# A change to a kernel

A Trainium2 kernel in raw Bass. Each change is traced through the code before it is run; then its result is given, and at the end why.

## The inputs

From the reference program:

~~~python
kernel_name = 'mk_cond_resid_d2_seqx_r8_4d8286'
_drawn_inputs = setup_inputs
def setup_inputs(seed: int=0):
    np.random.seed(seed)
    _w = jnp.asarray
    def _rec_inputs():
        import jax
        import jax.numpy as jnp
        _rk = jax.random.key(seed)
        x = -0.000125 + 0.9999 * jax.random.normal(jax.random.fold_in(_rk, 1), (64, 32, 512), jnp.float32)
        _lenS = 32 - jax.random.randint(jax.random.fold_in(_rk, 7), (64,), 0, max(1, 32 // 4) + 1, jnp.int32)
        _lenS2 = 32 - jax.random.randint(jax.random.fold_in(_rk, 8), (64,), 0, max(1, 32 // 4) + 1, jnp.int32)
        itok_B_3_7 = jax.random.randint(jax.random.fold_in(_rk, 11), (64,), 3, 8, jnp.int32)
        itok_B_0_15 = jax.random.randint(jax.random.fold_in(_rk, 12), (64,), 0, 16, jnp.int32)
        return (x, itok_B_3_7, itok_B_0_15)
    x, itok_B_3_7, itok_B_0_15 = _rec_inputs()
    def _L0_cond_setup():
        import jax, jax.numpy as jnp
        import numpy as np
        MAX_LORAS, OUT, IN = (8, 512, 512)
        B, S = (4, 256)
        key = jax.random.key(seed)
        k1, k2, k3 = jax.random.split(key, 3)
        x = jax.random.normal(k1, (B, S, IN), dtype=jnp.float32)
        weight = jax.random.normal(k2, (MAX_LORAS, OUT, IN), dtype=jnp.float32) * 0.02
        adapter_ids = jax.random.randint(k3, (B,), 0, MAX_LORAS, dtype=jnp.int32)
        return {'x': x, 'weight': weight, 'adapter_ids': adapter_ids}
    _L0_cond_all = _L0_cond_setup()
    _L0_cond_in = {k: v for k, v in _L0_cond_all.items() if k in ('weight',)}
    del _L0_cond_all
    def _L1_cond_setup():
        import jax, jax.numpy as jnp
        import numpy as np
        B, C, T = (64, 32, 512)
        S, D = (16, 32)
        key = jax.random.key(seed)
        k1, k2, k3 = jax.random.split(key, 3)
        x = jax.random.normal(k1, (B, C, T), dtype=jnp.float32)
        condition = jax.random.randint(k2, (B,), 0, S, dtype=jnp.int64)
        bound = float(np.sqrt(6.0 / C))
        weights = jax.random.uniform(k3, (S, C, D), dtype=jnp.float32, minval=-bound, maxval=bound)
        return {'x': x, 'condition': condition, 'weights': weights}
    _L1_cond_all = _L1_cond_setup()
    _L1_cond_in = {k: v for k, v in _L1_cond_all.items() if k in ('weights',)}
    del _L1_cond_all
    return {'x': x, 'itok_B_3_7': itok_B_3_7, 'itok_B_0_15': itok_B_0_15, 'L0_cond_weight': _L0_cond_in['weight'], 'L1_cond_weights': _L1_cond_in['weights']}
def setup_inputs(seed=0):
    import zlib
    import numpy as np
    out = dict(_drawn_inputs(seed))
    spreads = {}
    factors = {}
    for name, (base, spread) in spreads.items():
        noise = np.random.default_rng([zlib.crc32(name.encode()), seed]).standard_normal(out[name].shape)
        drawn = base * np.exp(spread * noise) if base else spread * noise
        out[name] = jnp.asarray(drawn.astype(out[name].dtype))
    for name, factor in factors.items():
        out[name] = (out[name] * factor).astype(out[name].dtype)
    return out
~~~

## The kernel

This version passes the check below. Lines that stand in the diff are not repeated here, as marked.

~~~python
from contextlib import ExitStack
import concourse.bass as bass
# ... lines 3 to 8 stand in the diff
ALU = mybir.AluOpType
AX = mybir.AxisListType
P = 128
BATCH, CH, STEPS = 64, 32, 512
ADAPTERS, CONDS = 8, 16
ROWS = BATCH * CH
SLOTS = P // CH
# ... lines 16 to 55 stand in the diff
        def sb(name, shape, dt=F32):
            return ctx.enter_context(nc.sbuf_tensor(name, shape, dt))
        def sem(name):
            return ctx.enter_context(nc.semaphore(name))
        w_raw = sb("w_raw", [P, RAW_BUFS, CHUNKS * STEPS])
        w_hi = sb("w_hi", [P, ADAPTERS, CHUNKS * STEPS], F32R)
        w_lo = sb("w_lo", [P, ADAPTERS, CHUNKS * STEPS], F32R)
        x_tile = sb("x_tile", [P, 2, STEPS])
        w1_rows = sb("w1_rows", [P, 2, CH])
        w1_eye = sb("w1_eye", [P, 2, CH])
        block = sb("block", [P, 2, P])
        u_hi = sb("u_hi", [P, 2, CHUNKS * P], F32R)
        u_lo = sb("u_lo", [P, 2, CHUNKS * P], F32R)
# ... lines 69 to 106 stand in the diff
        rows_zeroed = sem("rows_zeroed")
        table_step = sem("table_step")
# ... lines 109 to 115 stand in the diff
        eye_added = sem("eye_added")
        w_hi_ready = sem("w_hi_ready")
        w_split = sem("w_split")
        w1_eye_ready = sem("w1_eye_ready")
        block_ready = sem("block_ready")
        u_ready = sem("u_ready")
        u_hi_ready = sem("u_hi_ready")
        u_split = sem("u_split")
        z_ready = sem("z_ready")
        z_copied = sem("z_copied")
        z_stored = [sem(f"z_stored{i}") for i in range(2)]
        def const_of(start, width, rows=P):
            return cst[0:rows, start:start + width]
# ... lines 129 to 177 stand in the diff
                    w1_rows[:, t % 2, :], None, w1,
                    bass.IndirectOffsetOnAxis(ap=w1_index[:, t:t + 1], axis=0),
                    bounds_check=CONDS * CH - 1, oob_is_err=False).then_inc(w1_landed[t % 2], 16)
            def scatter(t):
                pool.wait_ge(z_copied, t + 1)
                nc.gpsimd.indirect_dma_start(
# ... lines 184 to 224 stand in the diff
                    z_out(t - 1, 1 - parity)
                u_high(t + 1, 1 - parity)
# ... lines 227 to 317 stand in the diff
                v.tensor_tensor(w1_eye[:, parity, :], w1_rows[:, parity, :], const_of(C_BLOCK, CH),
                                ALU.add).then_inc(w1_eye_ready, 1)
                dve.wait_ge(w1_eye_ready, t + 1)
                if not isinstance(t, int) or t >= 2:
                    dve.wait_ge(u_ready, t - 1)
                shape = [P, SLOTS, CH]
                v.tensor_tensor(block[:, parity, :].rearrange("p (j d) -> p j d", d=CH),
                                w1_eye[:, parity, :].unsqueeze(1).broadcast_to(shape),
                                const_of(C_MASK, SLOTS).unsqueeze(2).broadcast_to(shape),
                                ALU.mult).then_inc(block_ready, 1)
            def u_low(t, parity):
                dve.wait_ge(u_hi_ready, t + 1)
                if not isinstance(t, int) or t >= 2:
# ... lines 331 to 375 stand in the diff
                if not isinstance(t, int) or t >= 2:
                    pe.wait_ge(u_split, t - 1)
                for c in range(CHUNKS):
                    last = nc.tensor.matmul(u_ps[parity][:, c * P:(c + 1) * P],
# ... lines 380 to 408 stand in the diff
    x = np.ascontiguousarray(x)
    id0, id1 = np.asarray(itok_B_3_7), np.asarray(itok_B_0_15)
    ids = np.concatenate([id0[:, None], id1[:, None], np.broadcast_to(id0[None, :], (BATCH, BATCH))], axis=1)
    w0 = np.asarray(L0_cond_weight).transpose(0, 2, 1).reshape(ADAPTERS, CHUNKS, P, STEPS).transpose(0, 2, 1, 3)
    arrays = {
        "x": x.reshape(ROWS, STEPS),
        "ids": np.ascontiguousarray(ids),
        "w0": np.ascontiguousarray(w0).reshape(ADAPTERS, P, CHUNKS * STEPS),
        "w1": np.ascontiguousarray(np.asarray(L1_cond_weights).reshape(CONDS * CH, CH)),
        "const": constants(),
    }
    nc = bacc.Bacc("TRN2", target_bir_lowering=False, num_devices=1)
    args = {n: nc.dram_tensor(n, a.shape, mybir.dt.from_np(a.dtype), kind="ExternalInput").ap()
            for n, a in arrays.items()}
    out = nc.dram_tensor("out", (ROWS, STEPS), F32, kind="ExternalOutput").ap()
    build(nc, out=out, **args)
    done = run_bass_kernel_spmd(nc, [arrays], core_ids=[0])
    return done.results[0]["out"].reshape(BATCH, CH, STEPS)
~~~

## The check

Each version is built for the chip and then run in the instruction-level simulator with its race detector on. The run must end, and the outputs must be finite and agree with the reference within bounds. A version can fail by a data race, a semaphore race, a deadlock, NaN or inf, wrong values, a read of memory that it has not written, or a refusal by the build. The simulator fills memory that was never written with NaN and refuses most reads of bytes that still belong to an earlier tile.

## Change 1, to the kernel above

~~~diff
--- before.py
+++ after.py
@@ -3,6 +3,7 @@
 import numpy as np
 from concourse import mybir
 F32 = mybir.dt.float32
+BF16 = mybir.dt.bfloat16
 F32R = mybir.dt.float32r
 I32 = mybir.dt.int32
 U32 = mybir.dt.uint32
@@ -16,40 +17,30 @@
 CHUNKS = STEPS // P
 MIN_TILES = BATCH // SLOTS
 MAX_TILES = (BATCH + ADAPTERS * (SLOTS - 1)) // SLOTS
-PAIRS = MAX_TILES // 2
-MIN_PAIRS = MIN_TILES // 2
-LISTED = MAX_TILES + 2
 RAW_BUFS = 4
-C_IDENT = 0
-C_CHMASK = C_IDENT + P
-C_MASK = C_CHMASK + SLOTS
-C_XROW = C_MASK + SLOTS
+C_SLOT = 0
+C_BEFORE = C_SLOT + MAX_TILES * SLOTS
+C_XROW = C_BEFORE + BATCH
 C_WROW = C_XROW + 1
-C_BLOCK = C_WROW + 1
-C_SLOT = C_BLOCK + CH
-C_BATCH = C_SLOT + LISTED * SLOTS
-C_BEFORE = C_BATCH + P
-C_ONES = C_BEFORE + BATCH
-C_END = C_ONES + P
+C_IDENT = C_WROW + 1
+C_MASK = C_IDENT + P
+C_BLOCK = C_MASK + SLOTS
+C_END = C_BLOCK + CH
 M_USED = 0
 M_N_USED = M_USED + ADAPTERS
-M_N_PAIRS = M_N_USED + 1
-M_PLACE = M_N_PAIRS + 1
-M_END = M_PLACE + LISTED
+M_N_TILES = M_N_USED + 1
+M_PLACE = M_N_TILES + 1
+M_END = M_PLACE + MAX_TILES
 def constants():
     c = np.zeros((P, C_END), np.float32)
     row = np.arange(P)
-    c[:, C_IDENT:C_IDENT + P] = np.eye(P)
-    slot = row[:, None] // CH == np.arange(SLOTS)
-    c[:, C_CHMASK:C_CHMASK + SLOTS] = slot * CH
-    c[:, C_MASK:C_MASK + SLOTS] = slot
+    c[:, C_SLOT:C_BEFORE] = np.arange(MAX_TILES * SLOTS)
+    c[:, C_BEFORE:C_XROW] = np.arange(BATCH) < row[:, None]
     c[:, C_XROW] = ROWS + row % CH
     c[:, C_WROW] = row % CH
-    c[:, C_BLOCK:C_BLOCK + CH] = row[:, None] % CH == np.arange(CH)
-    c[:, C_SLOT:C_BATCH] = np.arange(LISTED * SLOTS)
-    c[:, C_BATCH:C_BEFORE] = row[:, None] - BATCH
-    c[:, C_BEFORE:C_ONES] = np.arange(BATCH) < row[:, None]
-    c[:, C_ONES:C_END] = 1.0
+    c[:, C_IDENT:C_MASK] = np.eye(P)
+    c[:, C_MASK:C_BLOCK] = row[:, None] // CH == np.arange(SLOTS)
+    c[:, C_BLOCK:C_END] = row[:, None] % CH == np.arange(CH)
     return c
 def build(nc, x, ids, w0, w1, const, out):
     with ExitStack() as ctx:
@@ -69,38 +60,37 @@
         z_tile = sb("z_tile", [P, 2, STEPS])
         cst = sb("cst", [P, C_END])
         idt = sb("idt", [BATCH, 2 + BATCH], I32)
-        idf = sb("idf", [BATCH, 2])
-        onehot = sb("onehot", [BATCH, ADAPTERS])
+        ones = sb("ones", [BATCH, P], BF16)
+        ones_row = sb("ones_row", [P, ADAPTERS])
+        onehot = sb("onehot", [BATCH, ADAPTERS], BF16)
+        below = sb("below", [BATCH, ADAPTERS])
         same_before = sb("same_before", [BATCH, BATCH])
         rank = sb("rank", [BATCH, 1])
-        id1_wide = sb("id1_wide", [BATCH, P])
-        tiles_i = sb("tiles_i", [P, ADAPTERS], I32)
-        tiles_s = sb("tiles_s", [P, ADAPTERS], I32)
-        tiles = sb("tiles", [P, ADAPTERS])
-        tiles_end = sb("tiles_end", [P, ADAPTERS])
-        tiles_from = sb("tiles_from", [P, ADAPTERS])
-        present = sb("present", [P, ADAPTERS])
-        places_end = sb("places_end", [P, ADAPTERS])
-        places = sb("places", [P, ADAPTERS])
-        named = sb("named", [P, ADAPTERS])
+        batch_at = sb("batch_at", [BATCH, SLOTS, P], BF16)
+        cond_at = sb("cond_at", [BATCH, SLOTS, P], BF16)
+        tiles = sb("tiles", [P, ADAPTERS], I32)
+        tiles_end = sb("tiles_end", [1, ADAPTERS])
+        present = sb("present", [1, ADAPTERS])
+        places_end = sb("places_end", [1, ADAPTERS])
+        named = sb("named", [1, ADAPTERS])
         at_place = sb("at_place", [1, ADAPTERS, ADAPTERS])
         base_terms = sb("base_terms", [BATCH, ADAPTERS])
         base = sb("base", [BATCH, 1])
-        in_slot = sb("in_slot", [BATCH, LISTED * SLOTS])
-        picked = sb("picked", [P, 2 * LISTED, SLOTS])
-        picked_sum = sb("picked_sum", [P, 2 * LISTED])
-        x_index = sb("x_index", [P, LISTED], U32)
-        w1_index = sb("w1_index", [P, LISTED], U32)
+        in_slot = sb("in_slot", [BATCH, MAX_TILES * SLOTS], BF16)
+        x_index = sb("x_index", [P, MAX_TILES], U32)
+        w1_index = sb("w1_index", [P, MAX_TILES], U32)
         last_tile = sb("last_tile", [1, 1])
-        tile_no = sb("tile_no", [1, LISTED])
-        ended = sb("ended", [1, LISTED, ADAPTERS])
-        half_i = sb("half_i", [1, 1], I32)
+        tile_no = sb("tile_no", [1, MAX_TILES])
+        ended = sb("ended", [1, MAX_TILES, ADAPTERS])
         meta = sb("meta", [1, M_END], I32)
         counts_ps = ctx.enter_context(nc.psum_tensor("counts_ps", [P, ADAPTERS], F32))
-        slots_ps = ctx.enter_context(nc.psum_tensor("slots_ps", [P, 2 * LISTED * SLOTS], F32))
+        batch_ps = ctx.enter_context(nc.psum_tensor("batch_ps", [P, MAX_TILES], F32))
+        cond_ps = ctx.enter_context(nc.psum_tensor("cond_ps", [P, MAX_TILES], F32))
         u_ps = [ctx.enter_context(nc.psum_tensor(f"u_ps{i}", [P, CHUNKS * P], F32)) for i in range(2)]
         z_ps = [ctx.enter_context(nc.psum_tensor(f"z_ps{i}", [P, STEPS], F32)) for i in range(2)]
         tables_landed = sem("tables_landed")
+        rest_landed = sem("rest_landed")
+        chunk_landed = [sem(f"chunk_landed{i}") for i in range(CHUNKS)]
         raw_landed = [sem(f"raw_landed{i}") for i in range(RAW_BUFS)]
         x_landed = [sem(f"x_landed{i}") for i in range(2)]
         w1_landed = [sem(f"w1_landed{i}") for i in range(2)]
@@ -109,7 +99,12 @@
         onehot_ready = sem("onehot_ready")
         counts_ready = sem("counts_ready")
         in_slot_ready = sem("in_slot_ready")
-        slots_ready = sem("slots_ready")
+        batch_ready = sem("batch_ready")
+        cond_ready = sem("cond_ready")
+        zeroed = sem("zeroed")
+        cond_zeroed = sem("cond_zeroed")
+        batch_at_ready = sem("batch_at_ready")
+        cond_at_ready = sem("cond_at_ready")
         used_ready = sem("used_ready")
         index_ready = sem("index_ready")
         meta_ready = sem("meta_ready")
@@ -129,49 +124,59 @@
         def entry(eng, at, largest, least=0):
             return eng.value_load(meta[0:1, at:at + 1] if isinstance(at, int) else meta[0:1, bass.ds(at, 1)],
                                   min_val=least, max_val=largest)
-        def optional_pairs(eng, n_pairs, pair, last=None):
-            def from_pair(i):
-                if i == PAIRS:
-                    if last:
-                        last(i)
-                    return
-                with eng.If(n_pairs > i):
-                    pair(i)
-                    from_pair(i + 1)
-                if last:
-                    with eng.Else():
-                        last(i)
-            from_pair(MIN_PAIRS)
-        SPLIT_PAIRS = (ADAPTERS - 2) // 2
+        SPLIT_TILES = ADAPTERS - 2
+        def split_count(k):
+            return CHUNKS + k
+        def slot_rows(at):
+            rows = at[:].rearrange("b j (i c) -> b (j i) c", c=CH)
+            return rows[:, 0:SLOTS * SLOTS:SLOTS + 1, :]
+        def loop_start(t):
+            assert t % 2 == 0
+            return t // 2
         prog = ctx.enter_context(nc.Block())
         @prog.sync
         def _(sp):
+            sp.dma_start(cst[:, 0:C_IDENT], const[:, 0:C_IDENT]).then_inc(tables_landed, 16)
             sp.dma_start(idt[:], ids).then_inc(tables_landed, 16)
-            sp.dma_start(cst[:], const).then_inc(tables_landed, 16)
+            sp.dma_start(cst[:, C_IDENT:C_END], const[:, C_IDENT:C_END]).then_inc(rest_landed, 16)
             sp.wait_ge(used_ready, 1)
+            which = entry(sp, M_USED, ADAPTERS - 1)
+            for c in range(CHUNKS):
+                sp.dma_start(w_raw[:, 0, c * STEPS:(c + 1) * STEPS],
+                             w0[bass.ds(which, 1), :, c * STEPS:(c + 1) * STEPS].rearrange("a p n -> p (a n)")
+                             ).then_inc(chunk_landed[c], 16)
             n_used = entry(sp, M_N_USED, ADAPTERS, 1)
             def load_from(k):
                 with sp.If(n_used > k):
                     if k >= RAW_BUFS:
-                        sp.wait_ge(w_split, k - RAW_BUFS + 1)
+                        sp.wait_ge(w_split, split_count(k - RAW_BUFS))
+                    for parity in range(2):
+                        sp.wait_ge(x_landed[parity], 16 * ((k - parity) // 2 + 1))
                     which = entry(sp, M_USED + k, ADAPTERS - 1)
                     sp.dma_start(w_raw[:, k % RAW_BUFS, :],
                                  w0[bass.ds(which, 1)].rearrange("a p n -> p (a n)")
                                  ).then_inc(raw_landed[k % RAW_BUFS], 16)
                     if k + 1 < ADAPTERS:
                         load_from(k + 1)
-            load_from(0)
+            load_from(1)
         @prog.gpsimd
         def _(pool):
+            nc.gpsimd.memset(batch_at[:], 0.0).then_inc(zeroed, 1)
+            nc.gpsimd.memset(ones[:], 1.0)
+            pool.wait_ge(zeroed, 1)
+            nc.gpsimd.iota(slot_rows(batch_at), pattern=[[0, SLOTS], [0, CH]], base=-BATCH,
+                           channel_multiplier=1,
+                           allow_small_or_imprecise_dtypes=True).then_inc(batch_at_ready, 1)
             nc.gpsimd.memset(x_tile[:], 0.0).then_inc(rows_zeroed, 1)
             pool.wait_ge(rows_zeroed, 1)
-            def gather(t):
+            def gather_x(t):
                 if t >= 2:
                     pool.wait_ge(u_ready, t - 1)
                 nc.gpsimd.indirect_dma_start(
                     x_tile[:, t % 2, :], None, x,
                     bass.IndirectOffsetOnAxis(ap=x_index[:, t:t + 1], axis=0),
                     bounds_check=ROWS - 1, oob_is_err=False).then_inc(x_landed[t % 2], 16)
+            def gather_w1(t):
                 if t >= 2:
                     pool.wait_ge(w1_eye_ready, t - 1)
                 nc.gpsimd.indirect_dma_start(
@@ -184,41 +189,56 @@
                     out, bass.IndirectOffsetOnAxis(ap=x_index[:, t:t + 1], axis=0),
                     z_tile[:, t % 2, :], None,
                     bounds_check=ROWS - 1, oob_is_err=False).then_inc(z_stored[t % 2], 16)
-            def pair(i):
-                for t in (2 * i, 2 * i + 1):
-                    gather(t + 2)
-                    if t >= 1:
-                        scatter(t - 1)
+            def finish(tiles):
+                scatter(tiles - 2)
+                scatter(tiles - 1)
+                for parity in range(2):
+                    pool.wait_ge(z_stored[parity], 16 * ((tiles + 1 - parity) // 2))
+            def ahead(t):
+                gather_x(t + 2)
+                gather_w1(t + 2)
+                if t >= 1:
+                    scatter(t - 1)
+            def from_tile(t):
+                if t + 2 == MAX_TILES:
+                    scatter(t - 1)
+                    finish(MAX_TILES)
+                    return
+                with pool.If(n_tiles > t + 2):
+                    ahead(t)
+                    from_tile(t + 1)
+                with pool.Else():
+                    scatter(t - 1)
+                    finish(t + 2)
             pool.wait_ge(index_ready, 1)
-            gather(0)
-            gather(1)
-            for i in range(MIN_PAIRS):
-                pair(i)
+            gather_x(0)
+            pool.wait_ge(index_ready, 2)
+            gather_w1(0)
+            gather_x(1)
+            gather_w1(1)
+            for t in range(MIN_TILES - 2):
+                ahead(t)
             pool.wait_ge(meta_ready, 1)
-            n_pairs = entry(pool, M_N_PAIRS, PAIRS, MIN_PAIRS)
-            def last(i):
-                scatter(2 * i - 1)
-                for parity in range(2):
-                    pool.wait_ge(z_stored[parity], 16 * i)
-                    pool.wait_ge(x_landed[parity], 16 * (i + 1))
-                    pool.wait_ge(w1_landed[parity], 16 * (i + 1))
-            optional_pairs(pool, n_pairs, pair, last)
+            n_tiles = entry(pool, M_N_TILES, MAX_TILES, MIN_TILES)
+            from_tile(MIN_TILES - 2)
         @prog.scalar
         def _(act):
+            act.wait_ge(cond_zeroed, 1)
+            act.wait_ge(tables_landed, 32)
+            nc.scalar.copy(slot_rows(cond_at),
+                           idt[:, 1:2].unsqueeze(2).broadcast_to([BATCH, SLOTS, CH])).then_inc(cond_at_ready, 1)
             def weight_hi(k):
-                act.wait_ge(eye_added, k + 1)
+                act.wait_ge(eye_added, split_count(k))
                 nc.scalar.copy(w_hi[:, k, :], w_raw[:, k % RAW_BUFS, :]).then_inc(w_hi_ready, 1)
             def u_high(t, parity):
                 act.wait_ge(u_ready, t + 1)
                 nc.scalar.copy(u_hi[:, parity, :], u_ps[parity][:]).then_inc(u_hi_ready, 1)
             def z_out(t, parity):
                 act.wait_ge(z_ready, t + 1)
-                uses = (t - parity) // 2 if isinstance(t, int) else (t - parity) * 8
-                if isinstance(t, int):
-                    if t >= 2:
-                        act.wait_ge(z_stored[parity], 16 * uses)
-                else:
-                    act.wait_ge(z_stored[parity], uses)
+                if not isinstance(t, int):
+                    act.wait_ge(z_stored[parity], (t - parity) * 8)
+                elif t >= 2:
+                    act.wait_ge(z_stored[parity], 16 * (t // 2))
                 nc.scalar.copy(z_tile[:, parity, :], z_ps[parity][:]).then_inc(z_copied, 1)
             def half(t, parity, k=None):
                 if not isinstance(t, int) or t >= 1:
@@ -227,91 +247,120 @@
                 if k is not None:
                     with act.If(n_used > k):
                         weight_hi(k)
-            def pair(i, k=None):
-                half(2 * i, 0, k)
-                half(2 * i + 1, 1, None if k is None else k + 1)
-            weight_hi(0)
+            def from_tile(t):
+                if t + 1 == MAX_TILES:
+                    z_out(t - 1, (t - 1) % 2)
+                    z_out(t, t % 2)
+                    return
+                with act.If(n_tiles > t + 1):
+                    half(t, t % 2)
+                    from_tile(t + 1)
+                with act.Else():
+                    z_out(t - 1, (t - 1) % 2)
+                    z_out(t, t % 2)
+            for c in range(CHUNKS):
+                act.wait_ge(eye_added, c + 1)
+                at = slice(c * STEPS, (c + 1) * STEPS)
+                nc.scalar.copy(w_hi[:, 0, at], w_raw[:, 0, at]).then_inc(w_hi_ready, 1)
+            u_high(0, 0)
             act.wait_ge(meta_ready, 1)
             n_used = entry(act, M_N_USED, ADAPTERS, 1)
-            n_pairs = entry(act, M_N_PAIRS, PAIRS, MIN_PAIRS)
-            u_high(0, 0)
+            n_tiles = entry(act, M_N_TILES, MAX_TILES, MIN_TILES)
             with act.If(n_used > 1):
                 weight_hi(1)
-            for i in range(SPLIT_PAIRS):
-                pair(i, 2 * i + 2)
-            with act.Fori(SPLIT_PAIRS, MIN_PAIRS) as i:
-                pair(i)
-            optional_pairs(act, n_pairs, pair, lambda pairs: z_out(2 * pairs - 1, 1))
+            for t in range(SPLIT_TILES):
+                half(t, t % 2, t + 2)
+            with act.Fori(loop_start(SPLIT_TILES), loop_start(MIN_TILES - 2)) as i:
+                half(2 * i, 0)
+                half(2 * i + 1, 1)
+            half(MIN_TILES - 2, 0)
+            from_tile(MIN_TILES - 1)
         @prog.vector
         def _(dve):
-            steps = [0]
-            def link(ins):
-                steps[0] += 1
+            marked = [0]
+            def mark(ins):
+                marked[0] += 1
                 ins.then_inc(table_step, 1)
-                dve.wait_ge(table_step, steps[0])
+                return marked[0]
+            def after(step):
+                dve.wait_ge(table_step, step)
             v = nc.vector
+            v.memset(cond_at[:], 0.0).then_inc(cond_zeroed, 1)
+            ones_set = mark(v.memset(ones_row[:], 1.0))
             dve.wait_ge(tables_landed, 32)
-            link(v.tensor_copy(idf[:], idt[:, 0:2]))
-            v.tensor_scalar(onehot[:], const_of(C_SLOT, ADAPTERS, BATCH), idf[:, 0:1], None,
-                            ALU.is_equal).then_inc(onehot_ready, 1)
-            link(v.scalar_tensor_tensor(same_before[:], idt[:, 2:2 + BATCH], idf[:, 0:1],
-                                        const_of(C_BEFORE, BATCH, BATCH), ALU.is_equal, ALU.mult,
-                                        accum_out=rank[:]))
-            link(v.tensor_scalar(id1_wide[:], const_of(C_ONES, P, BATCH), idf[:, 1:2], None, ALU.mult))
+            adapter_no = const_of(C_SLOT, ADAPTERS, BATCH)
+            v.tensor_scalar(onehot[:], adapter_no, idt[:, 0:1], None, ALU.is_equal).then_inc(onehot_ready, 1)
+            mark(v.tensor_scalar(below[:], adapter_no, idt[:, 0:1], None, ALU.is_lt))
+            ranked = mark(v.scalar_tensor_tensor(same_before[:], idt[:, 2:2 + BATCH], idt[:, 0:1],
+                                                 const_of(C_BEFORE, BATCH, BATCH), ALU.is_equal, ALU.mult,
+                                                 accum_out=rank[:]))
             dve.wait_ge(counts_ready, 1)
-            link(v.tensor_scalar(tiles_i[:], counts_ps[:], float(SLOTS - 1), None, ALU.add))
-            link(v.tensor_scalar(tiles_s[:], tiles_i[:], SLOTS.bit_length() - 1, None, ALU.logical_shift_right))
-            link(v.tensor_copy(tiles[:], tiles_s[:]))
-            link(v.tensor_scalar(present[:], tiles[:], 1.0, None, ALU.min))
-            link(v.tensor_tensor_scan(places_end[:], const_of(C_ONES, ADAPTERS), present[:], 0.0,
-                                      ALU.mult, ALU.add))
-            link(v.tensor_tensor(places[:], places_end[:], present[:], ALU.subtract))
-            link(v.tensor_tensor(named[:], present[:], const_of(C_SLOT, ADAPTERS), ALU.mult))
+            tiled = mark(v.tensor_scalar(tiles[:], counts_ps[:], 1.0 / SLOTS, 0.5 - 0.5 / SLOTS,
+                                         ALU.mult, ALU.add))
+            seen = mark(v.tensor_scalar(present[:], counts_ps[0:1, :], 0.0, None, ALU.is_gt))
+            after(tiled)
+            based = mark(v.scalar_tensor_tensor(base_terms[:], tiles[0:BATCH, :], float(SLOTS), below[:],
+                                                ALU.mult, ALU.mult, accum_out=base[:]))
+            after(seen)
+            placed = mark(v.tensor_tensor_scan(places_end[:], ones_row[0:1, :], present[:], 0.0,
+                                               ALU.mult, ALU.add))
+            after(based)
+            v.tensor_scalar(in_slot[:], const_of(C_SLOT, MAX_TILES * SLOTS, BATCH), rank[:], base[:],
+                            ALU.subtract, ALU.is_equal).then_inc(in_slot_ready, 1)
+            naming = mark(v.tensor_tensor(named[:], present[:], const_of(C_SLOT, ADAPTERS, 1), ALU.mult))
             sq = [1, ADAPTERS, ADAPTERS]
-            link(v.tensor_tensor(at_place[:],
-                                 const_of(C_SLOT, ADAPTERS, 1).unsqueeze(2).broadcast_to(sq),
-                                 places[0:1, :].unsqueeze(1).broadcast_to(sq), ALU.is_equal))
-            link(v.tensor_tensor(at_place[:], at_place[:],
-                                 named[0:1, :].unsqueeze(1).broadcast_to(sq), ALU.mult))
+            after(placed)
+            matched = mark(v.tensor_tensor(at_place[:],
+                                           const_of(C_SLOT + 1, ADAPTERS, 1).unsqueeze(2).broadcast_to(sq),
+                                           places_end[:].unsqueeze(1).broadcast_to(sq), ALU.is_equal))
+            tiled_to = mark(v.tensor_tensor_scan(tiles_end[:], ones_row[0:1, :], tiles[0:1, :], 0.0,
+                                                 ALU.mult, ALU.add))
+            after(matched)
+            matched = mark(v.tensor_tensor(at_place[:], at_place[:],
+                                           named[:].unsqueeze(1).broadcast_to(sq), ALU.mult))
+            dve.wait_ge(batch_ready, 1)
+            v.tensor_scalar(x_index[:], batch_ps[:], float(CH), const_of(C_XROW, 1), ALU.mult,
+                            ALU.add).then_inc(index_ready, 1)
+            after(matched)
             with nc.allow_low_precision(reason="small whole numbers"):
-                link(v.tensor_reduce(meta[:, M_USED:M_USED + ADAPTERS], at_place[:], AX.X, ALU.add))
-            v.tensor_copy(meta[:, M_N_USED:M_N_USED + 1],
-                          places_end[0:1, ADAPTERS - 1:ADAPTERS]).then_inc(used_ready, 1)
-            link(v.tensor_tensor_scan(tiles_end[:], const_of(C_ONES, ADAPTERS), tiles[:], 0.0,
-                                      ALU.mult, ALU.add))
-            link(v.tensor_tensor(tiles_from[:], tiles_end[:], tiles[:], ALU.subtract))
-            link(v.scalar_tensor_tensor(base_terms[:], tiles_from[0:BATCH, :], float(SLOTS), onehot[:],
-                                        ALU.mult, ALU.mult, accum_out=base[:]))
-            v.tensor_scalar(in_slot[:], const_of(C_SLOT, LISTED * SLOTS, BATCH), rank[:], base[:],
-                            ALU.subtract, ALU.is_equal).then_inc(in_slot_ready, 1)
-            dve.wait_ge(slots_ready, 1)
-            full = [P, 2 * LISTED, SLOTS]
-            link(v.tensor_tensor(picked[:], slots_ps[:].rearrange("p (t j) -> p t j", j=SLOTS),
-                                 const_of(C_CHMASK, SLOTS).unsqueeze(1).broadcast_to(full), ALU.mult))
-            link(v.tensor_reduce(picked_sum[:], picked[:], AX.X, ALU.add))
-            link(v.tensor_scalar(x_index[:], picked_sum[:, 0:LISTED], const_of(C_XROW, 1), None, ALU.add))
-            v.tensor_scalar(w1_index[:], picked_sum[:, LISTED:2 * LISTED], const_of(C_WROW, 1), None,
+                v.tensor_reduce(meta[:, M_USED:M_USED + ADAPTERS], at_place[:], AX.X,
+                                ALU.add).then_inc(used_ready, 1)
+            dve.wait_ge(cond_ready, 1)
+            v.tensor_scalar(w1_index[:], cond_ps[:], float(CH), const_of(C_WROW, 1), ALU.mult,
                             ALU.add).then_inc(index_ready, 1)
-            link(v.tensor_scalar(last_tile[:], tiles_end[0:1, ADAPTERS - 1:ADAPTERS], -1.0, None, ALU.add))
-            link(v.tensor_scalar(tile_no[:], const_of(C_SLOT, LISTED, 1), last_tile[:], None, ALU.min))
-            wide = [1, LISTED, ADAPTERS]
-            link(v.tensor_tensor(ended[:], tiles_end[0:1, :].unsqueeze(1).broadcast_to(wide),
-                                 tile_no[:].unsqueeze(2).broadcast_to(wide), ALU.is_le))
-            link(v.tensor_tensor(ended[:], ended[:], present[0:1, :].unsqueeze(1).broadcast_to(wide),
-                                 ALU.mult))
+            after(tiled_to)
+            lasting = mark(v.tensor_scalar(last_tile[:], tiles_end[:, ADAPTERS - 1:ADAPTERS], -1.0, None,
+                                           ALU.add))
+            mark(v.tensor_copy(meta[:, M_N_TILES:M_N_TILES + 1], tiles_end[:, ADAPTERS - 1:ADAPTERS]))
+            mark(v.tensor_copy(meta[:, M_N_USED:M_N_USED + 1], places_end[:, ADAPTERS - 1:ADAPTERS]))
+            after(lasting)
+            after(mark(v.tensor_scalar(tile_no[:], const_of(C_SLOT, MAX_TILES, 1), last_tile[:], None, ALU.min)))
+            wide = [1, MAX_TILES, ADAPTERS]
+            after(mark(v.tensor_tensor(ended[:], tiles_end[:].unsqueeze(1).broadcast_to(wide),
+                                       tile_no[:].unsqueeze(2).broadcast_to(wide), ALU.is_le)))
+            after(mark(v.tensor_tensor(ended[:], ended[:], present[:].unsqueeze(1).broadcast_to(wide),
+                                       ALU.mult)))
             with nc.allow_low_precision(reason="small whole numbers"):
-                link(v.tensor_reduce(meta[:, M_PLACE:M_PLACE + LISTED], ended[:], AX.X, ALU.add))
-            link(v.tensor_scalar(half_i[:], tiles_end[0:1, ADAPTERS - 1:ADAPTERS], 1.0, None, ALU.add))
-            v.tensor_scalar(meta[:, M_N_PAIRS:M_N_PAIRS + 1], half_i[:], 1, None,
-                            ALU.logical_shift_right).then_inc(meta_ready, 1)
-            def add_eye(k):
-                dve.wait_ge(raw_landed[k % RAW_BUFS], 16 * (k // RAW_BUFS + 1))
-                diag = w_raw[:, k % RAW_BUFS, :].rearrange("p (m c) -> p m c", c=P)[:, 0:CHUNKS * CHUNKS:CHUNKS + 1, :]
-                v.tensor_tensor(diag, diag, const_of(C_IDENT, P).unsqueeze(1).broadcast_to([P, CHUNKS, P]),
+                v.tensor_reduce(meta[:, M_PLACE:M_PLACE + MAX_TILES], ended[:], AX.X,
+                                ALU.add).then_inc(meta_ready, 1)
+            def diag_blocks(k, chunks):
+                blocks = w_raw[:, k % RAW_BUFS, :].rearrange("p (m c) -> p m c", c=P)
+                return blocks[:, chunks.start * (CHUNKS + 1):(chunks.stop - 1) * (CHUNKS + 1) + 1:CHUNKS + 1, :]
+            def add_eye(k, chunks=range(CHUNKS)):
+                diag = diag_blocks(k, chunks)
+                v.tensor_tensor(diag, diag, const_of(C_IDENT, P).unsqueeze(1).broadcast_to([P, len(chunks), P]),
                                 ALU.add).then_inc(eye_added, 1)
+            def weight_eye(k):
+                dve.wait_ge(raw_landed[k % RAW_BUFS], 16 * (k // RAW_BUFS if k % RAW_BUFS == 0 else k // RAW_BUFS + 1))
+                add_eye(k)
             def weight_lo(k):
-                dve.wait_ge(w_hi_ready, k + 1)
+                dve.wait_ge(w_hi_ready, split_count(k))
                 v.tensor_tensor(w_lo[:, k, :], w_raw[:, k % RAW_BUFS, :], w_hi[:, k, :].bitcast(F32),
+                                ALU.subtract).then_inc(w_split, 1)
+            def chunk_lo(c):
+                dve.wait_ge(w_hi_ready, c + 1)
+                at = slice(c * STEPS, (c + 1) * STEPS)
+                v.tensor_tensor(w_lo[:, 0, at], w_raw[:, 0, at], w_hi[:, 0, at].bitcast(F32),
                                 ALU.subtract).then_inc(w_split, 1)
             def diagonal(t, parity):
                 dve.wait_ge(w1_landed[parity], 16 * (t // 2 + 1) if isinstance(t, int) else (t - parity) * 8 + 16)
@@ -331,45 +380,62 @@
                     dve.wait_ge(z_ready, t - 1)
                 v.tensor_tensor(u_lo[:, parity, :], u_ps[parity][:], u_hi[:, parity, :].bitcast(F32),
                                 ALU.subtract).then_inc(u_split, 1)
-            def half(t, parity, k=None):
-                if k is None:
-                    diagonal(t + 2, parity)
-                    u_low(t + 1, 1 - parity)
+            def half(t, parity):
+                u_low(t + 1, 1 - parity)
+                diagonal(t + 2, parity)
+            def from_tile(t):
+                if t + 2 == MAX_TILES:
+                    u_low(t + 1, (t + 1) % 2)
                     return
-                with dve.If(n_used > k):
-                    add_eye(k)
-                diagonal(t + 2, parity)
-                u_low(t + 1, 1 - parity)
-                with dve.If(n_used > k):
-                    weight_lo(k)
-            def pair(i, k=None):
-                half(2 * i, 0, k)
-                half(2 * i + 1, 1, None if k is None else k + 1)
+                with dve.If(n_tiles > t + 2):
+                    half(t, t % 2)
+                    from_tile(t + 1)
+                with dve.Else():
+                    u_low(t + 1, (t + 1) % 2)
+            dve.wait_ge(rest_landed, 16)
+            for c in range(CHUNKS):
+                dve.wait_ge(chunk_landed[c], 16)
+                add_eye(0, range(c, c + 1))
+                if c == CHUNKS - 2:
+                    diagonal(0, 0)
+                if c >= 1:
+                    chunk_lo(c - 1)
+            chunk_lo(CHUNKS - 1)
+            u_low(0, 0)
+            diagonal(1, 1)
             dve.wait_ge(meta_ready, 1)
             n_used = entry(dve, M_N_USED, ADAPTERS, 1)
-            n_pairs = entry(dve, M_N_PAIRS, PAIRS, MIN_PAIRS)
-            diagonal(0, 0)
-            add_eye(0)
-            diagonal(1, 1)
-            weight_lo(0)
-            u_low(0, 0)
+            n_tiles = entry(dve, M_N_TILES, MAX_TILES, MIN_TILES)
             with dve.If(n_used > 1):
-                add_eye(1)
-                weight_lo(1)
-            for i in range(SPLIT_PAIRS):
-                pair(i, 2 * i + 2)
-            with dve.Fori(SPLIT_PAIRS, MIN_PAIRS) as i:
-                pair(i)
-            optional_pairs(dve, n_pairs, pair)
+                weight_eye(1)
+            for t in range(SPLIT_TILES + 1):
+                half(t, t % 2)
+                with dve.If(n_used > t + 1):
+                    weight_lo(t + 1)
+                    if t + 2 < ADAPTERS:
+                        with dve.If(n_used > t + 2):
+                            weight_eye(t + 2)
+            half(SPLIT_TILES + 1, (SPLIT_TILES + 1) % 2)
+            with dve.Fori(loop_start(SPLIT_TILES + 2), loop_start(MIN_TILES - 2)) as i:
+                half(2 * i, 0)
+                half(2 * i + 1, 1)
+            from_tile(MIN_TILES - 2)
         @prog.tensor
         def _(pe):
-            pe.wait_ge(tables_landed, 32)
+            pe.wait_ge(batch_at_ready, 1)
             pe.wait_ge(onehot_ready, 1)
-            nc.tensor.matmul(counts_ps[:], const_of(C_ONES, P, BATCH), onehot[:]).then_inc(counts_ready, 1)
+            nc.tensor.matmul(counts_ps[:], ones[:], onehot[:]).then_inc(counts_ready, 1)
             pe.wait_ge(in_slot_ready, 1)
-            n = LISTED * SLOTS
-            nc.tensor.matmul(slots_ps[:, 0:n], const_of(C_BATCH, P, BATCH), in_slot[:])
-            nc.tensor.matmul(slots_ps[:, n:2 * n], id1_wide[:], in_slot[:]).then_inc(slots_ready, 1)
+            slot_of = in_slot[:].rearrange("b (t j) -> b j t", j=SLOTS)
+            for j in range(SLOTS):
+                last = nc.tensor.matmul(batch_ps[:], batch_at[:, j, :], slot_of[:, j, :],
+                                        start=(j == 0), stop=(j == SLOTS - 1))
+            last.then_inc(batch_ready, 1)
+            pe.wait_ge(cond_at_ready, 1)
+            for j in range(SLOTS):
+                last = nc.tensor.matmul(cond_ps[:], cond_at[:, j, :], slot_of[:, j, :],
+                                        start=(j == 0), stop=(j == SLOTS - 1))
+            last.then_inc(cond_ready, 1)
             def stage1(t, parity):
                 pe.wait_ge(x_landed[parity], 16 * (t // 2 + 1) if isinstance(t, int) else (t - parity) * 8 + 16)
                 pe.wait_ge(block_ready, t + 1)
@@ -380,29 +446,47 @@
                                             x_tile[:, parity, c * P:(c + 1) * P], block[:, parity, :])
                 last.then_inc(u_ready, 1)
             def stage2(t, parity):
-                place = entry(pe, M_PLACE + t, ADAPTERS - 1)
+                if isinstance(t, int) and t == 0:
+                    place = None
+                else:
+                    place = entry(pe, M_PLACE + t, ADAPTERS - 1)
                 pe.wait_ge(u_split, t + 1)
-                pe.wait_ge(w_split, place + 1)
+                if place is not None:
+                    pe.wait_ge(w_split, place + split_count(0))
                 if not isinstance(t, int) or t >= 2:
                     pe.wait_ge(z_copied, t - 1)
-                passes = [(u, w, c) for c in range(CHUNKS) for u, w in ((u_hi, w_hi), (u_hi, w_lo), (u_lo, w_hi))]
-                for n, (u, w, c) in enumerate(passes):
-                    last = nc.tensor.matmul(z_ps[parity][:], u[:, parity, c * P:(c + 1) * P],
-                                            w[:, bass.ds(place, 1), c * STEPS:(c + 1) * STEPS],
-                                            start=(n == 0), stop=(n == len(passes) - 1))
+                for c in range(CHUNKS):
+                    if place is None:
+                        pe.wait_ge(w_split, c + 1)
+                    for n, (u, w) in enumerate(((u_hi, w_hi), (u_hi, w_lo), (u_lo, w_hi))):
+                        at = slice(c * STEPS, (c + 1) * STEPS)
+                        last = nc.tensor.matmul(z_ps[parity][:], u[:, parity, c * P:(c + 1) * P],
+                                                w[:, 0, at] if place is None else w[:, bass.ds(place, 1), at],
+                                                start=(c == 0 and n == 0), stop=(c == CHUNKS - 1 and n == 2))
                 last.then_inc(z_ready, 1)
-            def pair(i):
-                stage1(2 * i + 1, 1)
-                stage2(2 * i, 0)
-                stage1(2 * i + 2, 0)
-                stage2(2 * i + 1, 1)
+            def half(t, parity):
+                stage1(t + 1, 1 - parity)
+                stage2(t, parity)
+            def from_tile(t):
+                if t + 1 == MAX_TILES:
+                    stage2(t, t % 2)
+                    return
+                with pe.If(n_tiles > t + 1):
+                    half(t, t % 2)
+                    from_tile(t + 1)
+                with pe.Else():
+                    stage2(t, t % 2)
+            stage1(0, 0)
+            stage1(1, 1)
+            stage2(0, 0)
             pe.wait_ge(meta_ready, 1)
-            n_pairs = entry(pe, M_N_PAIRS, PAIRS, MIN_PAIRS)
-            stage1(0, 0)
-            pair(0)
-            with pe.Fori(1, MIN_PAIRS) as i:
-                pair(i)
-            optional_pairs(pe, n_pairs, pair)
+            n_tiles = entry(pe, M_N_TILES, MAX_TILES, MIN_TILES)
+            half(1, 1)
+            with pe.Fori(1, loop_start(MIN_TILES - 2)) as i:
+                half(2 * i, 0)
+                half(2 * i + 1, 1)
+            half(MIN_TILES - 2, 0)
+            from_tile(MIN_TILES - 1)
 def kernel(x, itok_B_3_7, itok_B_0_15, L0_cond_weight, L1_cond_weights):
     import concourse.bacc as bacc
     from concourse.bass_utils import run_bass_kernel_spmd
~~~

### Trace

1. The hunks, in order.
- Constants: the layout of `cst` is reordered. MAX_TILES = (64 + 8*3)//4 = 22 and MIN_TILES = 16. `meta` now holds M_USED 0..7, M_N_USED 8, M_N_TILES 9 and M_PLACE 10..31.
- Buffers: `ones`, `onehot`, `batch_at`, `cond_at` and `in_slot` are bf16, `below` and `ones_row` are new, and several tables shrink to one row. PSUM `slots_ps` becomes `batch_ps` and `cond_ps`.
- Semaphores: `rest_landed`, `chunk_landed`, `batch_ready`, `cond_ready`, `zeroed`, `cond_zeroed`, `batch_at_ready` and `cond_at_ready` are new.
- sync: the const load is split, weight 0 arrives in four chunks, and `load_from(1)` waits on `x_landed`.
- gpsimd: memsets, an iota, split gathers, and a per-tile tail.
- scalar: `cond_at`, chunked `w_hi`, and a per-tile tail.
- vector: `link` becomes `mark`/`after`, the tables are reordered, and weight 0 is split by chunk.
- tensor: bf16 counting, two accumulation groups, tile 0 by chunks, and a per-tile tail.

2. PSUM. Banks: counts 1, batch 1, cond 1, u 2, z 2, which is 7 of 8 at 2 KiB. `u_ps` is 512 fp32, one bank. The batch and cond groups lie in separate tensors, each with `start=(j == 0)`, so neither clears the other's bits. This closes.

3. Const split. C_SLOT, C_BEFORE, C_XROW and C_WROW lie below C_IDENT, and the early table operations use only these after `dve.wait_ge(tables_landed, 32)`, which two transfers of 16 fill. C_IDENT, C_MASK and C_BLOCK are read by `add_eye` and `diagonal` after `dve.wait_ge(rest_landed, 16)`. This closes.

4. Is `ones` written before the counting matmul reads it? `nc.gpsimd.memset(ones[:], 1.0)` carries no increment, and PE waits on `batch_at_ready`, posted by the later iota. The Trainium skill says that each Q7 core begins the next instruction only after finishing its own share of the one before, and that an instruction completes when all eight cores are done. The iota's completion therefore follows the memset on every core. The iota itself waits on `zeroed` for the buffer that it overwrites. This closes.

5. `cond_at`: the vector memset posts `cond_zeroed`, scalar waits for it and for `tables_landed` 32, the copy posts `cond_at_ready`, and PE waits for that. `ones_row` is read by the scan after `after(seen)`, whose step number is later than the memset's. This closes.

6. Arithmetic. For counts 0, 1, 4 and 5, count/4 + 0.375 is 0.375, 0.625, 1.375 and 1.625. Rounding to nearest gives 0, 1, 1 and 2, the tile counts wanted. `base` sums 4*tiles over adapters below the id, the first slot of the adapter. `places_end` compared with C_SLOT+1 picks place number k for a present adapter, and repeats for absent ones are multiplied by `named` = 0. An empty slot sums to 0, so `x_index` = 2048 + row, out of bounds and skipped. A filled one gives (b-64)*32 + 2048 + c. No fault here.

7. Slot ring of weights. For k = 4, `load_from` waits `w_split` for split_count(0) = 4, which is the four chunk subtractions of weight 0. `weight_eye(4)` waits raw_landed[0] ≥ 16*(4//4) = 16, the first load on that semaphore since weight 0 used `chunk_landed`. For k = 1, raw_landed[1] ≥ 16; for k = 5, 32. `weight_hi(1)` waits eye_added ≥ 5, and `weight_lo(1)` w_hi_ready ≥ 5. These counts agree.

8. Could the new `x_landed` waits on SP stall for ever? For k = 7 they want 16*4 on parity 0 and 16*4 on parity 1, gathers 0..7. Gather 7 needs `u_ready` ≥ 6, so tile 5 of stage 1, which depends on weights 1..5 at most through `z_copied` and `u_split`. Those weights are issued earlier. No cycle appears.

9. Reads of `meta`. gpsimd, scalar, vector and tensor each execute `wait_ge(meta_ready, 1)` before `entry(...)` of M_N_USED or M_N_TILES. PE's tile 0 uses `place = None`, so it reads no entry before that wait. For `load_from`, SP reads M_USED + k after `used_ready`, posted by the `tensor_reduce` that writes all eight M_USED words. Those readings are covered.

10. SP's remaining read: `n_used = entry(sp, M_N_USED, ADAPTERS, 1)`. The only wait before it is `sp.wait_ge(used_ready, 1)`; the four chunk `dma_start` lines between add increments and no wait. Who writes word 8? In the removed lines, `v.tensor_copy(meta[:, M_N_USED:M_N_USED + 1], ...)` itself carried `.then_inc(used_ready, 1)`, after the linked reduce. In the new lines `used_ready` sits on the reduce of M_USED. The write of word 8 is `mark(v.tensor_copy(meta[:, M_N_USED:M_N_USED + 1], places_end[...]))`, which increments only `table_step`.

11. Does anything else order that write before the SP read? On vector, after the reduce come `dve.wait_ge(cond_ready, 1)`, the `w1_index` operation, `after(tiled_to)`, `last_tile`, the M_N_TILES copy, and only then the M_N_USED copy. SP waits on neither `table_step`, `index_ready` nor `meta_ready`. `x_landed` waits do occur in `load_from`, but inside the `If(n_used > k)` that already used the value. Chunk transfers increment `chunk_landed` without SP waiting. Hence a vector write and an SP read of the same four bytes have no ordering.

12. What happens in time: SP issues one load and four DMAs after `used_ready`, while vector runs four short operations before the write lands. Either may come first. If the read comes first, word 8 is unwritten and carries the fill pattern; in both orders the accesses remain unordered.

13. Tails, briefly. For n tiles, gpsimd ends with scatters n-2 and n-1, and waits z_stored[0] ≥ 16*((n+1)//2) and z_stored[1] ≥ 16*(n//2), the true numbers. PE's and scalar's recursion stop at tile n-1. No second fault is found.

14. Weighing: the SP read of M_N_USED against vector's later copy is unsynchronised on every schedule, so the race detector should meet it near the start. A read of unwritten bytes is the alternative if the load lands first and is stopped there, and that depends on timing. The forecast is a data race on `meta`.

Verdict before the run: it fails with a data race (chance of passing: 4 in 100).

### Result

The version failed with a data race.

~~~text
RaceCondition: Single-core race (core 0)
READ(meta) without proper synchronization with prior op WRITE(meta) which is DVE instruction #20, but this READ is only synchronized with DVE instructions through #16.
Prior Instruction I-892 : DVE TensorCopy out=[dt.int32@meta_set+8:[[32, 1], [1, 1]]] in=[dt.float32@places_end_set+7:[[8, 1], [1, 1]]]  update:S[table_step]++1
Current Instruction I-86 :  SP TensorLoad out=[R[SP_tmp_load_meta_85]] in=[dt.int32@meta_set+8:[[32, 1], [1, 1]]] 
~~~

## Trying a fix

Steps 10 and 11 found this fault. The prior write, DVE #20, is I-892, the copy into `meta` word 8; I-86 is SP's load of M_N_USED, synchronized only through #16. `meta_ready` follows that copy; waiting there keeps the four chunk loads early.

~~~diff
--- before.py
+++ after.py
@@ -146,4 +146,5 @@
                              w0[bass.ds(which, 1), :, c * STEPS:(c + 1) * STEPS].rearrange("a p n -> p (a n)")
                              ).then_inc(chunk_landed[c], 16)
+            sp.wait_ge(meta_ready, 1)
             n_used = entry(sp, M_N_USED, ADAPTERS, 1)
             def load_from(k):
~~~

Vector posts `meta_ready` after `after(...)` waits whose counts include the M_N_USED copy, so SP's load is ordered behind it. Vector reaches that post without needing weight 1 or later, and the chunk loads are issued before the wait, so no cycle forms. The ring counts of steps 7 and 8 are unchanged. The remaining risk is a later fault that the early stop hid, such as a rounding or an ordering in the tails. Chance of passing: 86 in 100.

The patched version passed the check.

The run confirms that the race on the M_N_USED word is gone and that no later fault which the early stop hid shows in the simulator with these inputs; the patched version was not run on a chip. The patch cures the fault. It orders slightly more than that word needs: `load_from(1)` now also waits for the `tile_no`, `ended` and M_PLACE operations. The four chunk loads stay ahead of the wait.

## Why change 1 failed

The rule, from the code and the message: a semaphore covers only what completes before its increment. In the earlier passing kernel `used_ready` sat on the M_N_USED copy itself, after a linked reduce, so the one wait covered both the adapter list and its length. The change kept that wait and left the length outside it.

A chip could be harmed too: the Trainium skill's architecture page says engines run in parallel and unsynchronised access to the same memory is a real hazard. A stale count could make SP load the wrong number of weights (not run).

The trace in hindsight. Steps 10 and 11 decided it, and the message and the passing run of the patched version bear them out.

Step 6 is false in "`x_index` = 2048 + row": `c[:, C_XROW] = ROWS + row % CH`, so an empty slot gives 2048 to 2079, still above the bound 2047.

Step 2 rested on a guess, "counts 1, batch 1, cond 1": no printed line shows that raw `psum_tensor` gives each small tensor its own bank.

Step 12's doubt about order is settled for the failing run: the write is listed as prior, and a race was reported. The pass of the patched version settles, for the simulator and these inputs, the rounding in step 6. It settles the absence of a stall in step 8 only in part: the adapter ids drawn lie in 3 to 7, so at most five weights are used and the body of `load_from` for k = 7, the case that step 8 traces, never runs.

To carry over. When a change moves a semaphore increment to an earlier producer or reorders the writes behind it, list every word that each waiting engine reads after that wait and find the increment that follows each word's write, and check that the engine waits for that increment or a later one ordered behind it before it reads the word.
